# A change to a kernel

A Trainium2 kernel in raw Bass. Each change is traced through the code before it is run; then its result is given, and at the end why.

## The inputs

The reference program's inputs, by name, type and shape:

~~~text
L0_attn_a_X: float32 [8, 256, 128]
L0_attn_a_Wq: float32 [128, 256]
L0_attn_a_Wk: float32 [128, 256]
L0_attn_a_Wv: float32 [128, 256]
L0_attn_a_Wo: float32 [256, 128]
L0_attn_a_lambda_q1: float32 [16, 8]
L0_attn_a_lambda_k1: float32 [16, 8]
L0_attn_a_lambda_q2: float32 [16, 8]
L0_attn_a_lambda_k2: float32 [16, 8]
L0_attn_a_rms_scale: float32 [16]
L0_attn_b_Wq: float32 [128, 128]
L0_attn_b_Wk: float32 [128, 128]
L0_attn_b_Wv: float32 [128, 128]
L0_attn_b_Wo: float32 [128, 128]
L0_ffn_fc1_A: float32 [32, 128, 64]
L0_ffn_fc1_B: float32 [32, 64, 512]
L0_ffn_fc2_A: float32 [32, 512, 64]
L0_ffn_fc2_B: float32 [32, 64, 128]
L0_ffn_fc1_logits: float32 [32]
L0_ffn_fc2_logits: float32 [32]
~~~

## The kernel

This version passes the check below. Parts that the changes do not touch are left out, as marked.

~~~python
from contextlib import ExitStack
import numpy as np
import concourse.bass as bass
from concourse import mybir
F32 = mybir.dt.float32
BF16 = mybir.dt.bfloat16
I32 = mybir.dt.int32
ALU = mybir.AluOpType
ACT = mybir.ActivationFunctionType
AX = mybir.AxisListType.X
P = 128
SEQS, SEQ, D = 8, 256, 128
TILES = SEQS * SEQ // P
FIRST = 1
TPS = SEQ // P
HEADS, DH = 16, 8
DV = 2 * DH
MAPS = 2 * HEADS
F = 512
FCH = F // P
PRIMS, R = 32, 64
KR = PRIMS * R // P
LN_EPS = 1e-5
RMS_EPS = 1e-5
LIN_EPS = 1e-12
LAMBDA_INIT = 0.8
SCALE = float(1.0 / np.sqrt(DH))
NEG = -1e30
Q_PART = (0, 0, 1, 1, 0, 2)
K_PART = (0, 1, 0, 1, 2, 0)
TERMS = len(Q_PART)
SHIFT_ROWS = 2
SROWS = 96
XROWS = P
GMAPS = 16
GROUPS = SEQS * MAPS // GMAPS
UMAPS = 4
UNITS = SEQS * MAPS // UMAPS
UPG = GMAPS // UMAPS
UPS = MAPS // UMAPS
SLOTS = 16
BANKS_U = 3
PROBS = 4
L_SHIFT, L_EXP, L_PV, L_OT, L_VAUG = 4, 6, 8, 9, 5
L_DEN, L_DIFF, L_SQ, L_MS, L_NORM, L_OPT, L_OPROJ, L_STAT = 16, 17, 18, 19, 21, 22, 23, 23
ROOT_SEED = 0x5F3759DF
ROOT_STEPS, ROOT_FIRST = 11, 2
POINTS = 4
def live(index, count):
    return not isinstance(index, int) or 0 <= index < count
def past(value):
    return not isinstance(value, int) or value > 0
def repeat(eng, turns, turn):
    turn(0)
    with eng.Fori(1, turns) as it:
        turn(it)
def hybrid_kernel(nc, X, Wq, Wk, Wv, Wo, lq1, lk1, lq2, lk2, rms_scale, bWq, bWk, bWv, bWo,
# ... lines 58 to 60 left out
    parts_dram = nc.dram_tensor("qk_parts", (SEQS, 12, P, SEQ), BF16, kind="Internal").ap()
    with ExitStack() as ctx:
        def sb(name, shape, dt=F32):
            return ctx.enter_context(nc.sbuf_tensor(name, shape, dt))
        def sem(name):
            return ctx.enter_context(nc.semaphore(name))
        ps = ctx.enter_context(nc.psum_tensor("ps", [P, 8, 512], F32))
        xs = sb("xs", [P, TILES, D])
        moments = sb("moments", [P, TILES, 2])
        stats = sb("stats", [P, TILES, 6])
        shift_ln = sb("shift_ln", [P, TILES])
        moments_new = sb("moments_new", [P, 8, 2])
        rstd = sb("rstd", [P, TILES])
        std = sb("std", [P, TILES])
        eps = sb("eps", [P, 1])
        ident = sb("ident", [P, P])
        ident_bf = sb("ident_bf", [P, P], BF16)
        future_bf = sb("future_bf", [P, UMAPS, P], BF16)
        upto = sb("upto", [P, P])
# ... lines 80 to 103 left out
        qk_parts = sb("qk_parts_sb", [P, 2, 12, SEQ], BF16)
        qk_rest = sb("qk_rest", [P, 2, 2, 512])
# ... lines 106 to 109 left out
        def carve(at, shape, dt=F32, parts=P):
            n = int(np.prod(shape))
            words = n if dt == F32 else n // 2
            ap = arena[0:parts, at:at + words]
            if dt != F32:
                ap = ap.bitcast(dt)
            names = "abcdef"[:len(shape)]
            if len(shape) > 1:
                ap = ap.rearrange(f"p ({' '.join(names)}) -> p {' '.join(names)}",
                                  **{k: s for k, s in zip(names[1:], shape[1:])})
            return ap, at + words
        a1, at = carve(0, (PRIMS * R,))
        b1, at = carve(at, (KR, F))
        a2, at = carve(at, (FCH, PRIMS * R))
        b2, at = carve(at, (KR, D))
        stack23, at = carve(0, (2, 2, GMAPS, SEQ), BF16)
        vaug, at = carve(at, (2, TPS, HEADS, DV + 1))
        probs, at = carve(at, (PROBS, BANKS_U, 512))
        ot_sb, at = carve(at, (2, SEQ))
        o_sb, at = carve(at, (2, TPS, MAPS, DV + 1))
        rowmax, at = carve(at, (2, TPS, GMAPS))
        shift, at = carve(at, (2, SHIFT_ROWS, SEQ), BF16, GMAPS)
        rden, at = carve(at, (TPS, MAPS))
        rden2, at = carve(at, (TPS, HEADS))
        o1, at = carve(at, (TPS, HEADS, DV))
        o2, at = carve(at, (TPS, HEADS, DV))
        o_n, at = carve(at, (TPS, HEADS, DV))
        msum, at = carve(at, (TPS * HEADS,))
        mrms, at = carve(at, (TPS * HEADS,))
        root_half, at = carve(at, (TPS * HEADS,))
        root_tmp, at = carve(at, (TPS * HEADS,))
        oT, at = carve(at, (TPS, 2, P))
        def q_stack(slot):
            return stack01[:, slot, 0] if slot < 2 else stack23[:, slot - 2, 0]
        def k_stack(slot):
            return stack01[:, slot, 1] if slot < 2 else stack23[:, slot - 2, 1]
# ... lines 146 to 154 left out
        tick_pool, tick_dve = sem("tick_pool"), sem("tick_dve")
        small_in = sem("small_in")
        rms_in = sem("rms_in")
        factors_in = [sem(f"factors_in{i}") for i in range(4)]
        consts = sem("consts")
        eps_done = sem("eps_done")
        stats_done = sem("stats_done")
# ... lines 162 to 168 left out
        high_done = sem("high_done")
        rest_done = sem("rest_done")
        mid_done = sem("mid_done")
        low_done = sem("low_done")
# ... lines 173 to 196 left out
        def carry_wait(eng, tick):
            eng.sem_inc(tick, 1)
# ... lines 199 to 213 left out
        FGROUPS = 4 + KR
        with nc.Block() as block:
            @block.sync
            def _(sp):
                sp.dma_start(xs[:, 0:4, :], x_tiles[:, 0:4, :]).then_inc(x_in[0], 16)
                for i, w in enumerate((Wq, Wk, Wv)):
                    sp.dma_start(wqkv[:, i, :], w).then_inc(w_in, 16)
                for i in range(1, 4):
                    sp.dma_start(xs[:, 4 * i:4 * i + 4, :], x_tiles[:, 4 * i:4 * i + 4, :]).then_inc(x_in[i], 16)
                for i, w in enumerate((bWq, bWk, bWv, bWo)):
                    sp.dma_start(wb_raw[:, i, :], w).then_inc(small_in, 16)
                sp.dma_start(wo_raw[:, :, :], Wo.rearrange("(c p) n -> p c n", p=P)).then_inc(small_in, 16)
                for i, w in enumerate((lq1, lk1, lq2, lk2)):
                    sp.dma_start(lam_in[:, i, :],
                                 w.rearrange("h d -> (h d)").partition_broadcast(P)).then_inc(small_in, 16)
                for i, w in enumerate((fc1_logits, fc2_logits)):
                    sp.dma_start(logits[:, i, :], w.partition_broadcast(P)).then_inc(small_in, 16)
                for i in range(P // DV):
                    sp.dma_start(rms_col[DV * i:DV * (i + 1), :],
                                 rms_scale.rearrange("(p a) -> p a", a=1)).then_inc(rms_in, 16)
                sp.dma_start(a1, fc1_A.rearrange("k d r -> d k r")).then_inc(factors_in[0], 16)
                def load_fc1_b(half):
                    c = KR // 2 * half
                    sp.dma_start(b1[:, c:c + KR // 2], fc1_B.rearrange("k r f -> (k r) f")
                                 .rearrange("(c p) f -> p c f", p=P)[:, c:c + KR // 2]).then_inc(factors_in[1], 16)
                def load_fc2_a(chunk):
                    sp.dma_start(a2[:, chunk, :], fc2_A[:, chunk * P:(chunk + 1) * P, :].rearrange("k f r -> f k r"))\
                      .then_inc(factors_in[2], 16)
                for it in range(SEQS // 2):
                    for u in range(2):
                        sp.wait_ge(low_done, 2 * (2 * it + u) + 2)
                        sp.dma_start(parts_dram[2 * it + u].rearrange("c p t -> p c t"),
                                     qk_parts[:, u]).then_inc(parts_out[u], 16)
                    if it < 2:
                        load_fc1_b(it)
                    if it > 0:
                        load_fc2_a(it - 1)
                load_fc2_a(FCH - 1)
                sp.dma_start(b2, fc2_B.rearrange("k r f -> (k r) f").rearrange("(c p) f -> p c f", p=P))\
                  .then_inc(factors_in[3], 16)
                for u in range(2):
                    sp.wait_ge(parts_out[u], 16 * SEQS // 2)
                sp.wait_ge(consts, 11)
                for g in range(2):
                    load_stack(sp, g, g)
            @block.gpsimd
            def _(pool):
                nc.gpsimd.memset(eps[:], LN_EPS).then_inc(eps_done, 1)
                nc.gpsimd.memset(ident[:], 0.0)
                nc.gpsimd.memset(upto[:], 1.0)
                nc.gpsimd.memset(ones[:], 1.0)
                nc.gpsimd.memset(future_bf[:], 0.0).then_inc(consts, 1)
                pool.wait_ge(consts, 1)
                nc.gpsimd.affine_select(out=ident[:], in_=ident[:], compare_op=ALU.not_equal, fill=1.0,
                                        base=0, pattern=[[-1, P]], channel_multiplier=1).then_inc(consts, 1)
                nc.gpsimd.affine_select(out=upto[:], in_=upto[:], compare_op=ALU.is_ge, fill=0.0,
                                        base=0, pattern=[[1, P]], channel_multiplier=-1).then_inc(consts, 1)
                nc.gpsimd.affine_select(out=future_bf[:], in_=future_bf[:], compare_op=ALU.is_ge, fill=NEG,
                                        base=0, pattern=[[0, UMAPS], [-1, P]],
                                        channel_multiplier=1).then_inc(consts, 1)
                pool.wait_ge(consts, 2)
                nc.gpsimd.tensor_copy(ident_bf[:], ident[:]).then_inc(consts, 1)
                nc.gpsimd.memset(values[:, :, :, DV], 1.0)
                for slot in range(2):
                    fill_stacks(pool, slot, consts, 5 + 3 * slot)
                def turn(it):
                    for u in range(2):
                        for side in range(2):
                            pool.wait_ge(mid_done, 2 * (2 * it + u) + side + 1)
                            nc.gpsimd.tensor_tensor(
                                qk_parts[:, u, 8 + 2 * side:10 + 2 * side, :].rearrange("p c t -> p (c t)"),
                                qk_rest[:, u, side, :],
                                qk_parts[:, u, 4 + 2 * side:6 + 2 * side, :].rearrange("p c t -> p (c t)"),
                                op=ALU.subtract).then_inc(low_done, 1)
                repeat(pool, SEQS // 2, turn)
            @block.scalar
            def _(act):
                act.wait_ge(eps_done, 1)
                for i in range(4):
                    c = slice(4 * i, 4 * i + 4)
                    act.wait_ge(moments_done, 4 * i + 4)
                    nc.scalar.activation(std[:, c], moments[:, c, 1], ACT.Sqrt, bias=eps[:, 0:1]).then_inc(std_done, 1)
                def turn(it):
                    for u in range(2):
                        b = 2 * it + u
                        act.wait_ge(xT_done, b + 1)
                        nc.scalar.copy(xnT1[:, u, :], ps[:, 4 * u, 0:SEQ]).then_inc(xnT_done, 1)
                    for u in range(2):
                        b = 2 * it + u
                        if past(it):
                            act.wait_ge(parts_out[u], 16 * it)
                        for side in range(2):
                            act.wait_ge(proj_done, 3 * b + side + 1)
                            nc.scalar.copy(
                                qk_parts[:, u, 2 * side:2 * side + 2, :].rearrange("p c t -> p (c t)"),
                                ps[:, 4 * u + 1 + side, :]).then_inc(high_done, 1)
                        act.wait_ge(proj_done, 3 * b + 3)
                        for t in range(TPS):
                            last = nc.scalar.copy(values[:, TPS * b + t, :, 0:DV],
                                                  ps[:, 4 * u + 3, t * 256:(t + 1) * 256]
                                                  .rearrange("p (h d) -> p h d", h=HEADS))
                        last.then_inc(v_done, 1)
                repeat(act, SEQS // 2, turn)
                for i in range(2):
                    act.wait_ge(s_lg, 2)
                    nc.scalar.activation(lg_exp[:, i, :], logits[:, i, :], ACT.Exp, bias=lg_negmax[:, i:i + 1],
                                         accum_out=lg_sum[:, i:i + 1]).then_inc(s_lge, 1)
                act.wait_ge(s_lam, 2)
                nc.scalar.activation(lam_exp[:], lam_sum[:], ACT.Exp).then_inc(s_lame, 1)
                act.wait_ge(wbT_ps, 1)
                nc.scalar.copy(wbT[:].rearrange("p a b -> p (a b)"), ps[:, 4, :]).then_inc(wbT_done, 1)
                act.wait_ge(s_mix, 7)
                for i in range(5, FGROUPS, 2):
                    act.wait_ge(fT_ps, i + 1)
                    if i >= 8:
                        act.wait_ge(acc_done, i - 3)
                    nc.scalar.activation(a2T[:, (i - 4) % 4, :], ps[:, i % 2, :], ACT.Copy,
                                         scale=mix_col[:, 1, i - 4:i - 3]).then_inc(fT_done_act, 1)
                act.wait_ge(acc_done, FGROUPS)
                nc.scalar.copy(w2[:].rearrange("p a b -> p (a b)"), ps[:, 3, :]).then_inc(w12_done, 1)
            @block.vector
            def _(dve):
                for t in range(TILES):
                    if t % 4 == 0:
                        dve.wait_ge(x_in[t // 4], 16)
                    nc.vector.bn_stats(stats[:, t, :], xs[:, t, :]).then_inc(stats_done, 1)
                    if t % 4 == 3:
                        for j in range(t - 3, t + 1):
                            dve.wait_ge(stats_done, t + 1)
                            nc.vector.bn_aggr(moments[:, j, :], stats[:, j, :]).then_inc(moments_done, 1)
                for i in range(4):
                    c = slice(4 * i, 4 * i + 4)
                    dve.wait_ge(std_done, i + 1)
                    nc.vector.reciprocal(rstd[:, c], std[:, c]).then_inc(rstd_done, 1)
                def turn(it):
                    dve.wait_ge(rstd_done, it + 1)
                    if past(it):
                        dve.wait_ge(xT_done, 2 * it)
                    for u in range(2):
                        for t in range(TPS):
                            tile = 2 * (2 * it + u) + t
                            last = nc.vector.tensor_scalar(xn1[:, u, t, :], xs[:, tile, :],
                                                           moments[:, tile, 0:1], rstd[:, bass.ds(tile, 1)],
                                                           op0=ALU.subtract, op1=ALU.mult)
                        last.then_inc(xn_done, 1)
                    for u in range(2):
                        b = 2 * it + u
                        for side in range(2):
                            dve.wait_ge(high_done, 2 * b + side + 1)
                            if past(it):
                                dve.wait_ge(low_done, 4 * it)
                            nc.vector.tensor_tensor(
                                qk_rest[:, u, side, :], ps[:, 4 * u + 1 + side, :],
                                qk_parts[:, u, 2 * side:2 * side + 2, :].rearrange("p c t -> p (c t)"),
                                op=ALU.subtract).then_inc(rest_done, 1)
                        for side in range(2):
                            dve.wait_ge(rest_done, 2 * b + side + 1)
                            nc.vector.tensor_copy(
                                qk_parts[:, u, 4 + 2 * side:6 + 2 * side, :].rearrange("p c t -> p (c t)"),
                                qk_rest[:, u, side, :]).then_inc(mid_done, 1)
                repeat(dve, SEQS // 2, turn)
                dve.wait_ge(small_in, 16 * 11)
                for i in range(2):
                    nc.vector.tensor_reduce(out=lg_negmax[:, i:i + 1], in_=logits[:, i, :], axis=AX, op=ALU.max,
                                            negate=True).then_inc(s_lg, 1)
                for i in range(2):
                    nc.vector.tensor_tensor(lam_prod[:, i, :], lam_in[:, 2 * i, :], lam_in[:, 2 * i + 1, :],
                                            op=ALU.mult).then_inc(s_mix, 1)
                for i in range(2):
                    dve.wait_ge(s_mix, i + 1)
# ... lines 384 to 386 left out
                dve.wait_ge(s_lge, 2)
                nc.vector.reciprocal(lg_inv[:], lg_sum[:]).then_inc(s_mix, 1)
                dve.wait_ge(s_mix, 3)
                for i in range(2):
# ... lines 391 to 421 left out
            def _(pe):
                pe.wait_ge(consts, 5)
                pe.wait_ge(w_in, 16 * 3)
                def turn(it):
                    for u in range(2):
                        b = 2 * it + u
                        pe.wait_ge(xn_done, b + 1)
                        if past(it):
                            pe.wait_ge(xnT_done, 2 * it)
                        for t in range(TPS):
                            last = nc.tensor.transpose(ps[:, 4 * u, t * P:(t + 1) * P], xn1[:, u, t, :], ident[:])
                        last.then_inc(xT_done, 1)
                    for u in range(2):
                        b = 2 * it + u
                        pe.wait_ge(xnT_done, b + 1)
                        if past(it):
                            pe.wait_ge(rest_done, 4 * it)
                        for side in range(2):
                            for c in range(2):
                                last = nc.tensor.matmul(ps[:, 4 * u + 1 + side, c * SEQ:(c + 1) * SEQ],
                                                        wqkv[:, side, c * P:(c + 1) * P], xnT1[:, u, :],
                                                        start=True, stop=True)
                            last.then_inc(proj_done, 1)
                        if past(it):
                            pe.wait_ge(v_done, 2 * it)
                        for t in range(TPS):
                            last = nc.tensor.matmul(ps[:, 4 * u + 3, t * 256:(t + 1) * 256],
                                                    xnT1[:, u, t * P:(t + 1) * P], wqkv[:, 2, :],
                                                    start=True, stop=True)
                        last.then_inc(proj_done, 1)
# ... lines 452 to 458 left out
                def factor_transposes(i):
                    if i >= 2:
                        if i - 2 < 4 or i % 2 == 0:
                            pe.wait_ge(fT_done, min(i - 1, 4) + max(0, (i - 2 - 4) // 2 + 1))
                        else:
                            pe.wait_ge(fT_done_act, (i - 2 - 5) // 2 + 1)
                    for j in range(4):
                        if i < 4:
                            c = 4 * i + j
                            src = a1[:, c * P:(c + 1) * P]
                        else:
                            src = a2[:, j, (i - 4) * P:(i - 3) * P]
                        last = nc.tensor.transpose(ps[:, i % 2, j * P:(j + 1) * P], src, ident[:])
                    last.then_inc(fT_ps, 1)
                def factor_products(i):
                    if i < 4 or i % 2 == 0:
                        pe.wait_ge(fT_done, min(i + 1, 4) + max(0, (i - 4) // 2 + 1))
                    else:
                        pe.wait_ge(fT_done_act, (i - 5) // 2 + 1)
                    for j in range(4):
                        if i < 4:
                            c = 4 * i + j
                            last = nc.tensor.matmul(ps[:, 2, :], a1T[:, c, :], b1[:, c, :],
                                                    start=(c == 0), stop=(c == KR - 1))
                        else:
                            c = i - 4
                            last = nc.tensor.matmul(ps[:, 3, j * P:(j + 1) * P], a2T[:, c % 4, j * P:(j + 1) * P],
                                                    b2[:, c, :], start=(c == 0 and j == 0),
                                                    stop=(c == KR - 1), skip_group_check=True)
                    last.then_inc(acc_done, 1)
                for i in range(FGROUPS + 2):
                    if i == 0:
                        pe.wait_ge(factors_in[0], 16)
                    if i == 2:
                        pe.wait_ge(factors_in[1], 16 * 2)
                    if i == 4:
                        pe.wait_ge(factors_in[2], 16 * FCH)
                    if i == 6:
                        pe.wait_ge(factors_in[3], 16)
                    if i < FGROUPS:
                        factor_transposes(i)
                    if i >= 2:
# ... lines 501 to 510 left out
        scoredT = sem("scoredT")
# ... lines 512 to 530 left out
        S_BANK, T_BANK, O_BANK, OT_BANK, M_BANK = 0, 2, 4, 6, 7
        TAIL = UPS + 1
        TAIL_OUT = L_OPT - UPS
# ... lines 534 to 542 left out
        def unit(it, j, lag):
            return SLOTS * it + j - lag
        def group(it, j, lag):
            return (SLOTS // UPG) * it + (j - lag) // UPG
        def seq(it, j, lag):
            return (SLOTS // UPS) * it + (j - lag) // UPS
        def oprojs_before(it, j):
            return (SLOTS // UPS) * it + (j - L_OPROJ - 1) // UPS + 1
        def shifts_before(it, j):
            return (SLOTS // UPG) * it + (j - L_SHIFT - 1) // UPG + 1
# ... lines 553 to 555 left out
            def store_shift(g, slot):
                sp.wait_ge(shift_lo, g + 1)
                for part in range(SHIFT_ROWS):
                    sp.dma_start(q_stack(slot)[SROWS + part:SROWS + part + 1], shift[:, slot % 2, part, :])\
                      .then_inc(shift_in[slot], 16)
# ... lines 561 to 892 left out
        BT = 4
        PAIR = 2
        PT = PAIR * BT
        at = 0
        hT, at = carve(at, (PAIR, FCH, BT * P))
        f_xn, at = carve(at, (PAIR, BT, D))
        f_xnT, at = carve(at, (PAIR, BT * P))
        feed_end = at
        def feed_sems(tag):
            return {k: sem(f"{tag}_{k}") for k in "std rstd xn xT xnT up gelu down res st mom stored".split()}
        F1, F2 = feed_sems("f1"), feed_sems("f2")
        def half_std(act, half, done):
            c = slice(PT * half, PT * half + PT)
            nc.scalar.activation(std[:, c], moments[:, c, 1], ACT.Sqrt, bias=eps[:, 0:1]).then_inc(done, 1)
        def half_rstd(dve, half, std_sem, done):
            c = slice(PT * half, PT * half + PT)
            dve.wait_ge(std_sem, half + 1)
            nc.vector.reciprocal(rstd[:, c], std[:, c]).then_inc(done, 1)
            dve.wait_ge(done, half + 1)
        def half_shift(dve, half, done):
            c = slice(PT * half, PT * half + PT)
            nc.vector.scalar_tensor_tensor(out=shift_ln[:, c], in0=moments[:, c, 0], scalar=-1.0, in1=rstd[:, c],
                                           op0=ALU.mult, op1=ALU.mult).then_inc(done, 1)
        def feed_norm_scalar(act, S, turn):
            half_std(act, turn, S["std"])
            for u in range(PAIR):
                act.wait_ge(S["xT"], PAIR * turn + u + 1)
                nc.scalar.copy(f_xnT[:, u, :], ps[:, u, :]).then_inc(S["xnT"], 1)
        def feed_gelu_scalar(act, S, turn):
            for u in range(PAIR):
                k = PAIR * turn + u
                if turn > 0:
                    act.wait_ge(S["down"], k - 1)
                for c in range(FCH):
                    act.wait_ge(S["up"], FCH * k + c + 1)
                    nc.scalar.activation(hT[:, u, c, :], ps[:, 2 + c, :], ACT.Gelu_apprx_tanh)\
                        .then_inc(S["gelu"], 1)
        def feed_norm_vector(dve, S, turn):
            half_rstd(dve, turn, S["std"], S["rstd"])
            if turn > 0:
                dve.wait_ge(S["xT"], PAIR * turn)
            for u in range(PAIR):
                for t in range(BT):
                    tile = BT * (PAIR * turn + u) + t
                    last = nc.vector.tensor_scalar(f_xn[:, u, t, :], xs[:, tile, :], moments[:, tile, 0:1],
                                                   rstd[:, tile:tile + 1], op0=ALU.subtract, op1=ALU.mult)
                last.then_inc(S["xn"], 1)
        def feed_residual_vector(dve, S, turn):
            for u in range(PAIR):
                k = PAIR * turn + u
                x4 = xs[:, BT * k:BT * k + BT, :].rearrange("p t d -> p (t d)")
                dve.wait_ge(S["down"], k + 1)
                nc.vector.tensor_tensor(x4, ps[:, 6 + u, :], x4, op=ALU.add).then_inc(S["res"], 1)
                if S is F1:
                    dve.wait_ge(S["res"], k + 1)
                    token_moments(dve, tick_dve, BT * k, BT, S["st"], S["mom"], k, at=TPS)
        def feed_norm_tensor(pe, S, turn):
            for u in range(PAIR):
                pe.wait_ge(S["xn"], PAIR * turn + u + 1)
                if turn > 0:
                    pe.wait_ge(S["xnT"], PAIR * (turn - 1) + u + 1)
                for t in range(BT):
                    last = nc.tensor.transpose(ps[:, u, t * P:(t + 1) * P], f_xn[:, u, t, :], ident[:])
                last.then_inc(S["xT"], 1)
        def feed_up_tensor(pe, S, turn):
            for u in range(PAIR):
                k = PAIR * turn + u
                pe.wait_ge(S["xnT"], k + 1)
                for c in range(FCH):
                    if k > 0:
                        pe.wait_ge(S["gelu"], FCH * (k - 1) + c + 1)
                    nc.tensor.matmul(ps[:, 2 + c, :], w1[:, c * P:(c + 1) * P], f_xnT[:, u, :],
                                     start=True, stop=True).then_inc(S["up"], 1)
        def feed_down_tensor(pe, S, turn, last_bank_free):
            for u in range(PAIR):
                k = PAIR * turn + u
                pe.wait_ge(S["gelu"], FCH * (k + 1))
                if turn > 0:
                    pe.wait_ge(S["res"], k - 1)
                if u == 1:
                    pe.wait_ge(*last_bank_free)
                for t in range(BT):
                    for c in range(FCH):
                        last = nc.tensor.matmul(ps[:, 6 + u, t * D:(t + 1) * D], hT[:, u, c, t * P:(t + 1) * P],
                                                w2[:, c, :], start=(c == 0), stop=(c == FCH - 1))
                last.then_inc(S["down"], 1)
# ... lines 979 to 985 left out
        EG = 3
        at = feed_end
        xn, at = carve(at, (2, TPS, D))
        xnT, at = carve(at, (2, TPS * P))
        low, at = carve(at, (2, TPS, 2 * D))
        phi, at = carve(at, (2, TPS, 2 * D))
        vb, at = carve(at, (2, TPS, D))
        kv, at = carve(at, (2, TPS, E1, D))
        prod, at = carve(at, (2, E1, D))
        nd, at = carve(at, (2, TPS, E1, HEADS))
        inv, at = carve(at, (2, TPS, HEADS))
        o, at = carve(at, (2, TPS, D))
        oT_l, at = carve(at, (2, TPS * P))
        names = ("std rstd ln xn xT xnT qkv neg exp phi v kv pre prod nd inv oraw o oT oTs out res st mom").split()
        L = {k: sem(f"l_{k}") for k in names}
        PROJ, SUM, BACK = 1, 2, 3
# ... lines 1002 to 1046 left out
        def linear_scalar(act, amid):
            def emit(it, u):
                b = 2 * it + u
                if live(b, SEQS):
                    if past(b - 1):
                        act.wait_ge(L["xT"], b - 1)
                    for t in range(TPS):
                        tile = TPS * b + t
                        last = nc.scalar.activation(xn[:, u, t, :], xs[:, tile, :], ACT.Identity,
                                                    bias=shift_ln[:, bass.ds(tile, 1)],
                                                    scale=rstd[:, bass.ds(tile, 1)])
                    last.then_inc(L["xn"], 1)
                b, w = 2 * it + u - PROJ, (u - PROJ) % 2
                if live(b, SEQS):
                    for t in range(TPS):
                        act.wait_ge(L["qkv"], TPS * b + t + 1)
                        if past(b - 1):
                            act.wait_ge(L["phi"], TPS * (b - 1))
                        nc.scalar.activation(low[:, w, t, :], ps[:, 1 + t, 0:2 * D], ACT.Relu,
                                             scale=-1.0).then_inc(L["neg"], 1)
                        if past(b - 1):
                            act.wait_ge(L["kv"], 2 * TPS * (b - 1))
                        nc.scalar.copy(vb[:, w, t, :], ps[:, 1 + t, 2 * D:3 * D]).then_inc(L["v"], 1)
                        act.wait_ge(L["neg"], TPS * b + t + 1)
                        nc.scalar.activation(low[:, w, t, :], low[:, w, t, :], ACT.Exp, scale=-1.0)\
                            .then_inc(L["exp"], 1)
                b = 2 * it + u
                if live(b, SEQS):
                    act.wait_ge(L["xT"], b + 1)
                    if past(b - 1):
                        act.wait_ge(L["qkv"], TPS * (b - 1))
                    nc.scalar.copy(xnT[:, u, :], ps[:, 0, 0:TPS * P]).then_inc(L["xnT"], 1)
                b, w = 2 * it + u - BACK, (u - BACK) % 2
                if live(b, SEQS):
                    act.wait_ge(L["oT"], FIRST + b + 1)
                    if past(b - 1):
                        act.wait_ge(L["out"], FIRST + b - 1)
                    nc.scalar.copy(oT_l[:, w, :], ps[:, 7, 0:TPS * P]).then_inc(L["oTs"], 1)
            slots(act, emit, amid)
# ... lines 1086 to 1198 left out
        with nc.Block() as block:
            @block.sync
            def _(sp):
                attend_sync(sp)
                feed_store_sync(sp)
            @block.gpsimd
            def _(pool):
                attend_gpsimd(pool, lambda slot: None)
                linear_gpsimd(pool, lambda slot: None)
            @block.scalar
            def _(act):
                def amid_attend(slot):
                    if slot == TAIL:
                        act.wait_ge(mom2_done, FIRST + 2 * SEQS // 2)
                        feed_norm_scalar(act, F1, 0)
                    if slot == TAIL_OUT:
                        feed_gelu_scalar(act, F1, 0)
                def amid_linear(slot):
                    if slot == 0:
                        act.wait_ge(mom2_done, FIRST + 2 * SEQS)
                        feed_norm_scalar(act, F1, 1)
                        act.wait_ge(F1["mom"], 2 * PAIR)
                        act.wait_ge(F1["rstd"], 2)
                        half_std(act, 0, L["std"])
                        feed_gelu_scalar(act, F1, 1)
                        act.wait_ge(L["ln"], 1)
                    if slot == 1:
                        act.wait_ge(F1["mom"], 4 * PAIR)
                        half_std(act, 1, L["std"])
                    if slot == 4:
                        act.wait_ge(L["ln"], 2)
                    if slot == SEQS + 1:
                        act.wait_ge(L["mom"], 2 * SEQS // 2)
                        act.wait_ge(L["rstd"], 2)
                        feed_norm_scalar(act, F2, 0)
                    if slot == SEQS + 2:
                        feed_gelu_scalar(act, F2, 0)
                attend_scalar(act, amid_attend)
                linear_scalar(act, amid_linear)
                act.wait_ge(L["mom"], 2 * SEQS)
                feed_norm_scalar(act, F2, 1)
                feed_gelu_scalar(act, F2, 1)
            @block.vector
            def _(dve):
                def amid_attend(slot):
                    if slot == TAIL:
                        dve.wait_ge(scoredT, BANKS_U * UNITS)
                        feed_norm_vector(dve, F1, 0)
                    if slot == TAIL_OUT + 1:
                        feed_residual_vector(dve, F1, 0)
                def amid_linear(slot):
                    if slot == 0:
                        feed_norm_vector(dve, F1, 1)
                        dve.wait_ge(F1["xn"], 2 * PAIR)
                        half_rstd(dve, 0, L["std"], L["rstd"])
                        half_shift(dve, 0, L["ln"])
                    if slot == 1:
                        feed_residual_vector(dve, F1, 1)
                        half_rstd(dve, 1, L["std"], L["rstd"])
                        half_shift(dve, 1, L["ln"])
                    if slot == SEQS + 1:
                        dve.wait_ge(L["xn"], SEQS)
                        feed_norm_vector(dve, F2, 0)
                    if slot == SEQS + 2:
                        feed_residual_vector(dve, F2, 0)
                attend_vector(dve, amid_attend)
                linear_vector(dve, amid_linear)
                feed_norm_vector(dve, F2, 1)
                feed_residual_vector(dve, F2, 1)
            @block.tensor
            def _(pe):
                def amid_attend(slot):
                    if slot == TAIL:
                        pe.wait_ge(maxed, BANKS_U * UNITS)
                        feed_norm_tensor(pe, F1, 0)
                        pe.wait_ge(exp_done, BANKS_U * UNITS)
                        pe.wait_ge(ot_copied, UNITS)
                        feed_up_tensor(pe, F1, 0)
                        pe.wait_ge(o_copied, UNITS)
                        feed_down_tensor(pe, F1, 0, (resid_done, FIRST + SEQS - 1))
                        pe.wait_ge(F1["res"], PAIR)
                def amid_linear(slot):
                    if slot == 0:
                        feed_norm_tensor(pe, F1, 1)
                        feed_up_tensor(pe, F1, 1)
                        pe.wait_ge(F1["xnT"], 2 * PAIR)
                    if slot == 1:
                        feed_down_tensor(pe, F1, 1, (resid_done, FIRST + SEQS))
                    if slot == 2:
                        pe.wait_ge(F1["res"], 2 * PAIR)
                    if slot == SEQS + 1:
                        pe.wait_ge(L["xnT"], SEQS)
                        pe.wait_ge(L["phi"], TPS * SEQS)
                        feed_norm_tensor(pe, F2, 0)
                    if slot == SEQS + 2:
                        pe.wait_ge(L["prod"], 2 * EG * SEQS)
                        feed_up_tensor(pe, F2, 0)
                        feed_down_tensor(pe, F2, 0, (L["res"], SEQS - 1))
                        pe.wait_ge(F2["res"], PAIR)
                attend_tensor(pe, amid_attend)
                linear_tensor(pe, amid_linear)
                feed_norm_tensor(pe, F2, 1)
                feed_up_tensor(pe, F2, 1)
                feed_down_tensor(pe, F2, 1, (L["res"], SEQS))
_INS = ['L0_attn_a_X', 'L0_attn_a_Wq', 'L0_attn_a_Wk', 'L0_attn_a_Wv', 'L0_attn_a_Wo',
# ... lines 1304 to 1307 left out
_OUTS = [((SEQS, SEQ, D), 'float32')]
def kernel(**inputs):
# ... lines 1310 to 1315 left out
    for name in _INS:
        a = _np.ascontiguousarray(inputs[name])
        arrays[f"in_{name}_dram"] = a
        args.append(nc.dram_tensor(f"in_{name}_dram", a.shape, _mybir.dt.from_np(a.dtype), kind="ExternalInput").ap())
    for i, (shape, dtype) in enumerate(_OUTS):
        dt = _mybir.dt.from_np(_np.dtype(dtype))
        args.append(nc.dram_tensor(f"out_{i}_dram", shape, dt, kind="ExternalOutput").ap())
# ... lines 1323 to 1326 left out
~~~

## The check

Each version is built for the chip and then run in the instruction-level simulator with its race detector on. The run must end, and the outputs must be finite and agree with the reference within bounds. A version can fail by a data race, a semaphore race, a deadlock, NaN or inf, wrong values, a read of memory that it has not written, or a refusal by the build. The simulator fills memory that was never written with NaN and refuses most reads of bytes that still belong to an earlier tile.

## Change 1, to the kernel above

~~~diff
--- before.py
+++ after.py
@@ -73,6 +73,7 @@
         rstd = sb("rstd", [P, TILES])
         std = sb("std", [P, TILES])
         eps = sb("eps", [P, 1])
+        junk = sb("junk", [P, 1])
         ident = sb("ident", [P, P])
         ident_bf = sb("ident_bf", [P, P], BF16)
         future_bf = sb("future_bf", [P, UMAPS, P], BF16)
@@ -120,7 +121,7 @@
             return ap, at + words
         a1, at = carve(0, (PRIMS * R,))
         b1, at = carve(at, (KR, F))
-        a2, at = carve(at, (FCH, PRIMS * R))
+        a2, at = carve(at, (FCH, PRIMS, R))
         b2, at = carve(at, (KR, D))
         stack23, at = carve(0, (2, 2, GMAPS, SEQ), BF16)
         vaug, at = carve(at, (2, TPS, HEADS, DV + 1))
@@ -236,9 +237,11 @@
                     c = KR // 2 * half
                     sp.dma_start(b1[:, c:c + KR // 2], fc1_B.rearrange("k r f -> (k r) f")
                                  .rearrange("(c p) f -> p c f", p=P)[:, c:c + KR // 2]).then_inc(factors_in[1], 16)
-                def load_fc2_a(chunk):
-                    sp.dma_start(a2[:, chunk, :], fc2_A[:, chunk * P:(chunk + 1) * P, :].rearrange("k f r -> f k r"))\
-                      .then_inc(factors_in[2], 16)
+                def load_fc2_a(quarter):
+                    c = slice(PRIMS // 4 * quarter, PRIMS // 4 * (quarter + 1))
+                    for j in range(FCH):
+                        sp.dma_start(a2[:, j, c], fc2_A[c, j * P:(j + 1) * P].rearrange("k p r -> p k r"))\
+                          .then_inc(factors_in[2], 16)
                 for it in range(SEQS // 2):
                     for u in range(2):
                         sp.wait_ge(low_done, 2 * (2 * it + u) + 2)
@@ -248,7 +251,7 @@
                         load_fc1_b(it)
                     if it > 0:
                         load_fc2_a(it - 1)
-                load_fc2_a(FCH - 1)
+                load_fc2_a(3)
                 sp.dma_start(b2, fc2_B.rearrange("k r f -> (k r) f").rearrange("(c p) f -> p c f", p=P))\
                   .then_inc(factors_in[3], 16)
                 for u in range(2):
@@ -345,6 +348,21 @@
                     c = slice(4 * i, 4 * i + 4)
                     dve.wait_ge(std_done, i + 1)
                     nc.vector.reciprocal(rstd[:, c], std[:, c]).then_inc(rstd_done, 1)
+                def split(it, u):
+                    b = 2 * it + u
+                    for side in range(2):
+                        dve.wait_ge(high_done, 2 * b + side + 1)
+                        if past(b):
+                            dve.wait_ge(low_done, 2 * b)
+                        nc.vector.tensor_tensor(
+                            qk_rest[:, u, side, :], ps[:, 4 * u + 1 + side, :],
+                            qk_parts[:, u, 2 * side:2 * side + 2, :].rearrange("p c t -> p (c t)"),
+                            op=ALU.subtract).then_inc(rest_done, 1)
+                    for side in range(2):
+                        dve.wait_ge(rest_done, 2 * b + side + 1)
+                        nc.vector.tensor_copy(
+                            qk_parts[:, u, 4 + 2 * side:6 + 2 * side, :].rearrange("p c t -> p (c t)"),
+                            qk_rest[:, u, side, :]).then_inc(mid_done, 1)
                 def turn(it):
                     dve.wait_ge(rstd_done, it + 1)
                     if past(it):
@@ -356,22 +374,11 @@
                                                            moments[:, tile, 0:1], rstd[:, bass.ds(tile, 1)],
                                                            op0=ALU.subtract, op1=ALU.mult)
                         last.then_inc(xn_done, 1)
-                    for u in range(2):
-                        b = 2 * it + u
-                        for side in range(2):
-                            dve.wait_ge(high_done, 2 * b + side + 1)
-                            if past(it):
-                                dve.wait_ge(low_done, 4 * it)
-                            nc.vector.tensor_tensor(
-                                qk_rest[:, u, side, :], ps[:, 4 * u + 1 + side, :],
-                                qk_parts[:, u, 2 * side:2 * side + 2, :].rearrange("p c t -> p (c t)"),
-                                op=ALU.subtract).then_inc(rest_done, 1)
-                        for side in range(2):
-                            dve.wait_ge(rest_done, 2 * b + side + 1)
-                            nc.vector.tensor_copy(
-                                qk_parts[:, u, 4 + 2 * side:6 + 2 * side, :].rearrange("p c t -> p (c t)"),
-                                qk_rest[:, u, side, :]).then_inc(mid_done, 1)
+                    if past(it):
+                        split(it - 1, 1)
+                    split(it, 0)
                 repeat(dve, SEQS // 2, turn)
+                split(SEQS // 2 - 1, 1)
                 dve.wait_ge(small_in, 16 * 11)
                 for i in range(2):
                     nc.vector.tensor_reduce(out=lg_negmax[:, i:i + 1], in_=logits[:, i, :], axis=AX, op=ALU.max,
@@ -467,7 +474,7 @@
                             c = 4 * i + j
                             src = a1[:, c * P:(c + 1) * P]
                         else:
-                            src = a2[:, j, (i - 4) * P:(i - 3) * P]
+                            src = a2[:, j, 2 * (i - 4):2 * (i - 3)].rearrange("p k r -> p (k r)")
                         last = nc.tensor.transpose(ps[:, i % 2, j * P:(j + 1) * P], src, ident[:])
                     last.then_inc(fT_ps, 1)
                 def factor_products(i):
@@ -491,8 +498,8 @@
                         pe.wait_ge(factors_in[0], 16)
                     if i == 2:
                         pe.wait_ge(factors_in[1], 16 * 2)
-                    if i == 4:
-                        pe.wait_ge(factors_in[2], 16 * FCH)
+                    if i >= 4 and (i - 4) % 4 == 0 and i < FGROUPS:
+                        pe.wait_ge(factors_in[2], 16 * FCH * ((i - 4) // 4 + 1))
                     if i == 6:
                         pe.wait_ge(factors_in[3], 16)
                     if i < FGROUPS:
@@ -899,25 +906,35 @@
         f_xnT, at = carve(at, (PAIR, BT * P))
         feed_end = at
         def feed_sems(tag):
-            return {k: sem(f"{tag}_{k}") for k in "std rstd xn xT xnT up gelu down res st mom stored".split()}
+            return {k: sem(f"{tag}_{k}") for k in "std rstd ln xn xT xnT up gelu down res st mom stored".split()}
         F1, F2 = feed_sems("f1"), feed_sems("f2")
-        def half_std(act, half, done):
+        def load_table(act, function):
+            nc.scalar.activation(junk[:], eps[:], function)
+        def half_std(act, half, S):
             c = slice(PT * half, PT * half + PT)
-            nc.scalar.activation(std[:, c], moments[:, c, 1], ACT.Sqrt, bias=eps[:, 0:1]).then_inc(done, 1)
-        def half_rstd(dve, half, std_sem, done):
+            nc.scalar.activation(std[:, c], moments[:, c, 1], ACT.Sqrt, bias=eps[:, 0:1]).then_inc(S["std"], 1)
+        def half_rstd(dve, half, S):
             c = slice(PT * half, PT * half + PT)
-            dve.wait_ge(std_sem, half + 1)
-            nc.vector.reciprocal(rstd[:, c], std[:, c]).then_inc(done, 1)
-            dve.wait_ge(done, half + 1)
-        def half_shift(dve, half, done):
-            c = slice(PT * half, PT * half + PT)
+            dve.wait_ge(S["std"], half + 1)
+            nc.vector.reciprocal(rstd[:, c], std[:, c]).then_inc(S["rstd"], 1)
+            dve.wait_ge(S["rstd"], half + 1)
             nc.vector.scalar_tensor_tensor(out=shift_ln[:, c], in0=moments[:, c, 0], scalar=-1.0, in1=rstd[:, c],
-                                           op0=ALU.mult, op1=ALU.mult).then_inc(done, 1)
+                                           op0=ALU.mult, op1=ALU.mult).then_inc(S["ln"], 1)
+        def normed_rows(act, out_tile, tile):
+            return nc.scalar.activation(out_tile, xs[:, tile, :], ACT.Identity, bias=shift_ln[:, bass.ds(tile, 1)],
+                                        scale=rstd[:, bass.ds(tile, 1)])
         def feed_norm_scalar(act, S, turn):
-            half_std(act, turn, S["std"])
+            act.wait_ge(S["ln"], turn + 1)
+            if turn > 0:
+                act.wait_ge(S["xT"], PAIR * turn)
+            for u in range(PAIR):
+                for t in range(BT):
+                    last = normed_rows(act, f_xn[:, u, t, :], BT * (PAIR * turn + u) + t)
+                last.then_inc(S["xn"], 1)
             for u in range(PAIR):
                 act.wait_ge(S["xT"], PAIR * turn + u + 1)
                 nc.scalar.copy(f_xnT[:, u, :], ps[:, u, :]).then_inc(S["xnT"], 1)
+            load_table(act, ACT.Gelu_apprx_tanh)
         def feed_gelu_scalar(act, S, turn):
             for u in range(PAIR):
                 k = PAIR * turn + u
@@ -927,16 +944,6 @@
                     act.wait_ge(S["up"], FCH * k + c + 1)
                     nc.scalar.activation(hT[:, u, c, :], ps[:, 2 + c, :], ACT.Gelu_apprx_tanh)\
                         .then_inc(S["gelu"], 1)
-        def feed_norm_vector(dve, S, turn):
-            half_rstd(dve, turn, S["std"], S["rstd"])
-            if turn > 0:
-                dve.wait_ge(S["xT"], PAIR * turn)
-            for u in range(PAIR):
-                for t in range(BT):
-                    tile = BT * (PAIR * turn + u) + t
-                    last = nc.vector.tensor_scalar(f_xn[:, u, t, :], xs[:, tile, :], moments[:, tile, 0:1],
-                                                   rstd[:, tile:tile + 1], op0=ALU.subtract, op1=ALU.mult)
-                last.then_inc(S["xn"], 1)
         def feed_residual_vector(dve, S, turn):
             for u in range(PAIR):
                 k = PAIR * turn + u
@@ -954,8 +961,8 @@
                 for t in range(BT):
                     last = nc.tensor.transpose(ps[:, u, t * P:(t + 1) * P], f_xn[:, u, t, :], ident[:])
                 last.then_inc(S["xT"], 1)
-        def feed_up_tensor(pe, S, turn):
-            for u in range(PAIR):
+        def feed_up_tensor(pe, S, turn, blocks=range(PAIR)):
+            for u in blocks:
                 k = PAIR * turn + u
                 pe.wait_ge(S["xnT"], k + 1)
                 for c in range(FCH):
@@ -1052,9 +1059,7 @@
                         act.wait_ge(L["xT"], b - 1)
                     for t in range(TPS):
                         tile = TPS * b + t
-                        last = nc.scalar.activation(xn[:, u, t, :], xs[:, tile, :], ACT.Identity,
-                                                    bias=shift_ln[:, bass.ds(tile, 1)],
-                                                    scale=rstd[:, bass.ds(tile, 1)])
+                        last = normed_rows(act, xn[:, u, t, :], tile)
                     last.then_inc(L["xn"], 1)
                 b, w = 2 * it + u - PROJ, (u - PROJ) % 2
                 if live(b, SEQS):
@@ -1210,60 +1215,71 @@
                 def amid_attend(slot):
                     if slot == TAIL:
                         act.wait_ge(mom2_done, FIRST + 2 * SEQS // 2)
+                        half_std(act, 0, F1)
                         feed_norm_scalar(act, F1, 0)
                     if slot == TAIL_OUT:
                         feed_gelu_scalar(act, F1, 0)
+                        load_table(act, ACT.Sqrt)
                 def amid_linear(slot):
                     if slot == 0:
                         act.wait_ge(mom2_done, FIRST + 2 * SEQS)
+                        half_std(act, 1, F1)
+                        act.wait_ge(F1["mom"], 2 * PAIR)
+                        act.wait_ge(F1["rstd"], 1)
+                        half_std(act, 0, L)
                         feed_norm_scalar(act, F1, 1)
-                        act.wait_ge(F1["mom"], 2 * PAIR)
-                        act.wait_ge(F1["rstd"], 2)
-                        half_std(act, 0, L["std"])
-                        feed_gelu_scalar(act, F1, 1)
                         act.wait_ge(L["ln"], 1)
                     if slot == 1:
+                        feed_gelu_scalar(act, F1, 1)
+                        load_table(act, ACT.Exp)
+                    if slot == 3:
                         act.wait_ge(F1["mom"], 4 * PAIR)
-                        half_std(act, 1, L["std"])
+                        act.wait_ge(F1["rstd"], 2)
+                        half_std(act, 1, L)
                     if slot == 4:
                         act.wait_ge(L["ln"], 2)
+                    if slot == SEQS:
+                        act.wait_ge(L["mom"], 2 * SEQS // 2)
+                        act.wait_ge(L["rstd"], 1)
+                        half_std(act, 0, F2)
                     if slot == SEQS + 1:
-                        act.wait_ge(L["mom"], 2 * SEQS // 2)
-                        act.wait_ge(L["rstd"], 2)
                         feed_norm_scalar(act, F2, 0)
                     if slot == SEQS + 2:
                         feed_gelu_scalar(act, F2, 0)
+                        load_table(act, ACT.Sqrt)
                 attend_scalar(act, amid_attend)
                 linear_scalar(act, amid_linear)
                 act.wait_ge(L["mom"], 2 * SEQS)
+                act.wait_ge(L["rstd"], 2)
+                half_std(act, 1, F2)
                 feed_norm_scalar(act, F2, 1)
                 feed_gelu_scalar(act, F2, 1)
             @block.vector
             def _(dve):
                 def amid_attend(slot):
                     if slot == TAIL:
-                        dve.wait_ge(scoredT, BANKS_U * UNITS)
-                        feed_norm_vector(dve, F1, 0)
+                        half_rstd(dve, 0, F1)
                     if slot == TAIL_OUT + 1:
                         feed_residual_vector(dve, F1, 0)
                 def amid_linear(slot):
                     if slot == 0:
-                        feed_norm_vector(dve, F1, 1)
+                        half_rstd(dve, 1, F1)
+                        dve.wait_ge(F1["xn"], PAIR)
+                        half_rstd(dve, 0, L)
+                    if slot == 2:
+                        feed_residual_vector(dve, F1, 1)
+                    if slot == 3:
                         dve.wait_ge(F1["xn"], 2 * PAIR)
-                        half_rstd(dve, 0, L["std"], L["rstd"])
-                        half_shift(dve, 0, L["ln"])
-                    if slot == 1:
-                        feed_residual_vector(dve, F1, 1)
-                        half_rstd(dve, 1, L["std"], L["rstd"])
-                        half_shift(dve, 1, L["ln"])
-                    if slot == SEQS + 1:
-                        dve.wait_ge(L["xn"], SEQS)
-                        feed_norm_vector(dve, F2, 0)
+                        half_rstd(dve, 1, L)
+                    if slot == SEQS:
+                        dve.wait_ge(L["xn"], SEQS // 2)
+                        half_rstd(dve, 0, F2)
                     if slot == SEQS + 2:
                         feed_residual_vector(dve, F2, 0)
                 attend_vector(dve, amid_attend)
                 linear_vector(dve, amid_linear)
-                feed_norm_vector(dve, F2, 1)
+                dve.wait_ge(L["xn"], SEQS)
+                half_rstd(dve, 1, F2)
                 feed_residual_vector(dve, F2, 1)
             @block.tensor
             def _(pe):
@@ -1280,11 +1296,13 @@
                 def amid_linear(slot):
                     if slot == 0:
                         feed_norm_tensor(pe, F1, 1)
-                        feed_up_tensor(pe, F1, 1)
+                        feed_up_tensor(pe, F1, 1, [0])
                         pe.wait_ge(F1["xnT"], 2 * PAIR)
                     if slot == 1:
+                        feed_up_tensor(pe, F1, 1, [1])
+                        pe.wait_ge(F1["gelu"], FCH * (2 * PAIR - 1) + 1)
+                    if slot == 2:
                         feed_down_tensor(pe, F1, 1, (resid_done, FIRST + SEQS))
-                    if slot == 2:
                         pe.wait_ge(F1["res"], 2 * PAIR)
                     if slot == SEQS + 1:
                         pe.wait_ge(L["xnT"], SEQS)
~~~

### Trace

1. Diff in order.
- New SBUF tensor `junk` [P,1].
- `a2` becomes (FCH, PRIMS, R), the same 8192 words.
- `load_fc2_a` loads quarters: four DMAs each, 16 DMAs in all, on `factors_in[2]`. The last call is `load_fc2_a(3)`.
- DVE: `split(it, u)` is taken out of the turn. u=1 is delayed by one turn, with a final call after `repeat`. It touches `qk_rest`, `qk_parts`, banks 4u+1 and 4u+2, `rest_done` and `mid_done`.
- PE: new slice of `a2`, and waits on `factors_in[2]` at i=4, 8, 12, 16.
- Feed: `ln` semaphores, `load_table`, `half_std`/`half_rstd` taking S, `normed_rows`. The `f_xn` writer moves from DVE to ACT. `feed_norm_vector` is gone, and with it the `scoredT` wait. `feed_up_tensor` takes `blocks`.
- Schedules of the scalar, vector and tensor blocks move.

2. `junk` costs 4 bytes per partition. It is written by ACT from `eps`; the pool fills `eps` and ACT waits `eps_done` at its start. Nothing reads `junk`. The value sqrt, exp or gelu of 1e-5 is finite. Repeated writes of it come from one engine, with semaphore waits between them. Closed on data.

3. Shapes of the `a2` load. For quarter 1, j=2: `c` = 8:16, destination `a2[:, 2, 8:16]` is [128, 8, 64], source `fc2_A[8:16, 256:384]` is (8,128,64), rearranged to (128,8,64). They match. The transpose of i=4 reads `2*(i-4):2*(i-3)`, primitives 0:2, 128 columns; i=19 reads 30:32. These are the old columns (i-4)*128. i=4..7 needs primitives 0..7 = quarter 0, i=8..11 quarter 1, i=16..19 quarter 3. Bytes and indices are right.

4. Do the new counts guard those quarters? Each quarter adds 4 x 16 = 64. The wait is `pe.wait_ge(factors_in[2], 16 * FCH * ((i - 4) // 4 + 1))`: 64, 128, 192, 256. All 16 DMAs increment the same semaphore. Between quarters SP waits only on `low_done` and issues the parts stores; before quarter 3 it waits for nothing between the last turn's issues. No line makes SP wait for quarter 0 to land before quarter 1 is issued, and none makes it wait for PE to pass the count 64. So at the wait for 64, quarters 1 to 3 may all be in flight.

5. Could queue order save this? The Trainium skill's page on DMA bandwidth and descriptors says completion is not FIFO per issuing engine, and that two DMAs in flight sharing one semaphore let the later one's engine completions fill the count. Example: three DMAs of quarter 0 give 48, the fourth gives 10 of its 16, and quarter 1 supplies 6. If quarter 0 were still in flight then, the count would be 64 while part of `a2[:, 3, 0:8]` has not landed. The old wait at i=4 was for 64 = all four DMAs then issued, so no mixture could meet it. The new last wait, 256, has that property. The waits of 128 and 192 can be met by different increments.

6. Does another wait order it? PE reaches i=4 after `factors_in[0]`, `factors_in[1]` and `fT_done`. The first two concern other DMAs: `a1` and `b1` landing says nothing of `a2`. `low_done`, on which later quarters depend, depends on the projections and not on `factors_in[2]`. `factors_in[3]` at i=6 comes after the i=4 read and is its own DMA. Lines 452-458 and 501-510 are left out, but the issuing side, SP, is printed here and has no wait on `factors_in[2]`. The suspicion stands: a partial wait on a shared semaphore.

7. `split`. Turn 0: `split(0,0)`, b=0, no `low_done` wait. Turn 1: `split(0,1)`, b=1, waits `high_done` 3 and 4 and `low_done` 2; then `split(1,0)`, b=2, waits `low_done` 4. The pool does b in order, 2 per b, so every one is reachable. The final call has b=7, `high_done` 15, 16, `low_done` 14. The increments of `rest_done` remain in b order.

8. Does the delay stall PE? PE turn 1 first transposes, needing `xn_done` 3 and 4, which DVE gives before `split(0,1)`. It then waits `rest_done` 4, given by `split(0,1)`, which needs only turn 0's copies by ACT. ACT turn 1 u=1 waits `parts_out[1]` 16; SP stores b=1 after `low_done` 4, which follows `split(0,1)`. No cycle. PE's overwrite of banks 5 and 6 is held by `rest_done` 4*it.

9. Removal of `dve.wait_ge(scoredT, ...)`. `f_xn` lies at arena words 4096..5120, inside `stack23` (0..16384), which the score matmuls read. ACT now writes it. At slot TAIL = 9 the exp lag 6 has run out, and an ACT exp reads transposed scores, so ACT would have seen them all; `attend_scalar` is left out, so that rests on lag arithmetic only. PE's own wait on `exp_done` follows `feed_norm_tensor`. No printed line fails here.

10. `rstd`, `std`, `shift_ln` reuse. `half_rstd(dve,0,L)` waits `F1["xn"]` 2, so ACT's reads of tiles 0..7 are over; `half_std(act,0,L)` waits `F1["rstd"]` 1. Half 1 waits `F1["xn"]` 4 and `F1["rstd"]` 2. F2 half 0 waits `L["xn"]` 4, half 1 waits 8. ACT reads `shift_ln` after `ln`. Ordered.

11. Slots 0 to 2 of the linear phase. PE puts up k=2 in slot 0; ACT runs gelu in slot 1; PE up k=3 waits gelu 9..12, then 13, which frees bank 2 before the projections' t=1 reaches `ps[:, 1 + t]`. `feed_down_tensor` in slot 2 waits gelu 12 and 16; DVE takes the residual in slot 2, and ACT waits `mom` 8 in slot 3. gelu k=3 needs `down` 2, long met. No cycle in printed lines; `slots` and the linear tensor and vector bodies are left out.

12. Weighing. Data shapes, the split delay and the statistics reuse close. The one finding is steps 4 to 6: the partial waits on `factors_in[2]`, first met at i=4. It is a property of the ordering and holds on every schedule for a checker of semaphore order; stale `a2` bytes are the possible consequence. The forecast is a semaphore race, with a plain data race on `a2` as the next most likely name for it.

Verdict before the run: it fails with a semaphore race (chance of passing: 14 in 100).

### Result

The version failed with a semaphore race.

~~~text
SemaphoreRace: PE (I-760) waits for semaphore $111 factors_in2 >= 128, which can be met by SP (I-97) (incremented it to 80), SP (I-98) (incremented it to 96), SP (I-99) (incremented it to 112), SP (I-100) (incremented it to 128) and also by SP (I-109) (incremented it to 208), SP (I-110) (incremented it to 224), SP (I-111) (incremented it to 240), SP (I-112) (incremented it to 256): on hardware the wait may pass after either.
~~~

## Trying a fix

Steps 4 to 6 found it: PE's I-760, `factors_in2 >= 128`, counts SP's quarter 1 (I-97 to I-100, 80 to 128), but quarter 3 (I-109 to I-112, 208 to 256) can fill that count. SP must see each earlier quarter complete before issuing the next; this needs no new semaphore.

~~~diff
--- before.py
+++ after.py
@@ -239,4 +239,6 @@
                                  .rearrange("(c p) f -> p c f", p=P)[:, c:c + KR // 2]).then_inc(factors_in[1], 16)
                 def load_fc2_a(quarter):
+                    if quarter > 0:
+                        sp.wait_ge(factors_in[2], 16 * FCH * quarter)
                     c = slice(PRIMS // 4 * quarter, PRIMS // 4 * (quarter + 1))
                     for j in range(FCH):
~~~

SP waits for 64, 128 and 192 before quarters 1, 2 and 3, so every later increment is ordered after those PE counts at 64, 128 and 192. Each SP wait needs only DMAs already issued, so it closes no cycle. PE's staged waits and the quarter loads stay. The main risk is a second fault hidden by this one, in the moved feed schedules or the `stack23` reuse of step 9, where bodies are left out. Chance of passing: 73 in 100.

The patched version passed the check.

The run confirms that the patched version passes the check; it was not run on a chip. The SP waits cure the fault, but give up overlap: no two `a2` quarters are in flight together, and each wait also holds SP's later DMAs. The cause's "SP must see each earlier quarter complete" is too strong: a semaphore per quarter would also stop later quarters from filling an earlier count. No other printed place needs mending.

## Why change 1 failed

The rule that decides the case is that a count on a shared DMA semaphore proves its own DMAs complete only if later increments are ordered after the wait, or after the increments that it counts. The Trainium skill's page on DMA bandwidth and descriptors supports it. Before the change PE waited for 64, the full total of all `a2` loads, so no further increment existed.

That outcome was not run.

The trace in hindsight. The verdict before the run was right, decided by steps 4 to 6. The example in step 5 recounts correctly: 48 + 10 + 6 = 64.

Step 8 is false where it says `split(0,1)` "needs only turn 0's copies by ACT". With b = 1 it also waits for `low_done` 2, which the pool gives. Those two increments follow `split(0,0)`, so its finding of no cycle still stands.

Step 12 puts the finding as "first met at i=4"; the reported wait is for 128, which is i = 8. The message bears out that wait alone and says nothing of the wait for 192.

Step 9 is false where it puts `stack23` at arena words 0..16384. It has 2 * 2 * 16 * 256 = 16384 BF16 elements, which `carve` lays in 8192 words, so it spans words 0..8192. `f_xn` at 4096..5120 still lies inside it, so the concern in that step stands.

Step 9 rested on lag arithmetic for left-out lines, and step 11 left `slots` and the linear bodies unseen. The patched version leaves those parts of the change in place, so its pass settles these doubts for the check only. The trace named no second fault, and the run showed none.

To carry over. When a load waited for at its full total is split into pieces consumed one at a time, check whether each partial wait on the shared DMA semaphore can be filled by pieces that are ordered neither after that wait nor after the pieces that it counts.
